# A change to a kernel

A Trainium2 kernel in Tile for eight cores. Each change is traced through the code before it is run; then its result is given, and at the end why.

## The inputs

From the reference program:

~~~python
kernel_name = 'mk_macaron_d1_jaxref_r2_a0cfcf'
_drawn_inputs = setup_float32
def setup_float32(seed: int=0):
    np.random.seed(seed)
    _w = jnp.asarray
    def _L0_attn_setup():
        import jax, jax.numpy as jnp
        import numpy as np
        import math
        B, T, E = (1, 1024, 512)
        H = 16
        D = E // H
        L = 64
        key = jax.random.key(0)
        ks = jax.random.split(key, 7)
        s = lambda fan: 1.0 / math.sqrt(fan)
        return {'hidden_states': jax.random.normal(ks[0], (B, T, E), dtype=jnp.float32), 'Wq': jax.random.normal(ks[1], (E, E), dtype=jnp.float32) * s(E), 'Wk_down': jax.random.normal(ks[2], (L, E), dtype=jnp.float32) * s(E), 'Wv_down': jax.random.normal(ks[3], (L, E), dtype=jnp.float32) * s(E), 'q_to_latent': jax.random.normal(ks[4], (H, D, L), dtype=jnp.float32) * s(D), 'v_up': jax.random.normal(ks[5], (H, L, D), dtype=jnp.float32) * s(L), 'Wout': jax.random.normal(ks[6], (E, E), dtype=jnp.float32) * s(E)}
    _L0_attn_in = _L0_attn_setup()
    def _L0_ffn_setup():
        import jax, jax.numpy as jnp
        import numpy as np
        CAPACITY_RATIO = 0.75
        key = jax.random.key(0)
        k1, k2, k3 = jax.random.split(key, 3)
        B, L, D = (4, 4096, 512)
        x = jax.random.normal(k1, (B, L, D), dtype=jnp.float32)
        w_router = jax.random.normal(k2, (D,), dtype=jnp.float32) * 0.02
        w_block = jax.random.normal(k3, (D, D), dtype=jnp.float32) * 0.02
        return {'x': x, 'w_router': w_router, 'w_block': w_block}
    _L0_ffn_in = _L0_ffn_setup()
    _d = {'L0_attn_hidden_states': _L0_attn_in['hidden_states'], 'L0_attn_Wq': _L0_attn_in['Wq'], 'L0_attn_Wk_down': _L0_attn_in['Wk_down'], 'L0_attn_Wv_down': _L0_attn_in['Wv_down'], 'L0_attn_q_to_latent': _L0_attn_in['q_to_latent'], 'L0_attn_v_up': _L0_attn_in['v_up'], 'L0_attn_Wout': _L0_attn_in['Wout'], 'L0_ffn_w_router': _L0_ffn_in['w_router'], 'L0_ffn_w_block': _L0_ffn_in['w_block']}
    _x0 = _d['L0_attn_hidden_states']
    _d['L0_attn_hidden_states'] = jax.random.normal(jax.random.fold_in(jax.random.key(0), 1), (8, 1024, 512), dtype=_x0.dtype)
    del _x0
    return _d
def setup_float32(seed=0):
    import zlib
    import numpy as np
    out = dict(_drawn_inputs(seed))
    spreads = {}
    factors = {}
    for name, (base, spread) in spreads.items():
        noise = np.random.default_rng([zlib.crc32(name.encode()), seed]).standard_normal(out[name].shape)
        drawn = base * np.exp(spread * noise) if base else spread * noise
        out[name] = jnp.asarray(drawn.astype(out[name].dtype))
    for name, factor in factors.items():
        out[name] = (out[name] * factor).astype(out[name].dtype)
    return out
def setup_inputs():
    return {k: jnp.asarray(v).astype(jnp.bfloat16) for k, v in setup_float32(0).items()}
~~~

## The kernel

This version passes the check below. Parts that the changes do not touch are left out, as marked.

~~~python
from concourse import bass, mybir
from concourse.libnrt import PhysicalAddress, get_dma_mask_from_physical, logical_to_physical_core_id
F = mybir.dt.float32
B = mybir.dt.bfloat16
AF = mybir.ActivationFunctionType
ALU = mybir.AluOpType
AX = mybir.AxisListType
PSUM = bass.MemoryType.PSUM
ET = mybir.EngineType
T, E, H, D, L = 1024, 512, 16, 32, 64
NT, KT_, NCH, CW = 8, 4, 4, 256
KSEL = 768
WARM0, WARM1 = 2.7, 4200
EPS = 1e-5
def input_shard_spec():
    return {"L0_attn_hidden_states": (("core_a", "core_b", "hbm"), None, None)}
QD = 5
POSTP = (20, 38, 50, 64)
POSTS = 22
class Sched:
    LAT = {"PE": 0.2, "ACT": 0.17, "DVE": 0.15, "POOL": 0.15, "SP": 2.2}
    SLOTS = {"ms": 2, "cx": 1, "lg3": 1, "lg2": 1, "s": 5}
    SWITCH = 0.108
    HOLD = {"PE": 0.5, "ACT": 0.6, "DVE": 0.6, "POOL": 0.6, "SP": 0.3}
    def __init__(self):
        self.ops, self.ready_keys, self.by_key = [], {}, {}
    def ext(self, key, t):
        self.ready_keys[key] = t
    def op(self, eng, cost, fn, r=(), w=(), alloc=None, free=None, prio=0.0, mode=0, cols=0):
        o = dict(eng=eng, cost=cost, fn=fn, r=list(r), w=list(w), alloc=alloc, free=list(free or ()), prio=prio, mode=mode, id=len(self.ops), cols=cols)
        for k in o["w"]:
            self.by_key.setdefault(k, []).append(o["id"])
        self.ops.append(o)
        return o
# ... lines 35 to 57 left out
        slots = {t: [0.0] * n for t, n in self.SLOTS.items()}
# ... lines 59 to 138 left out
def kernel(tc, ins, outs):
    nc = tc.nc
    V, S, G, PE, SP = nc.vector, nc.scalar, nc.gpsimd, nc.tensor, nc.sync
# ... lines 142 to 144 left out
    with tc.tile_pool(name="cst", bufs=1) as cst:
        wk_cm = tc.tile_pool(name="wk", bufs=2, reuse_waits="tile")
        wk = wk_cm.__enter__()
        psM_cm = tc.tile_pool(name="psM", bufs=1, space=PSUM, reuse_waits="tile")
        psM = psM_cm.__enter__()
        psS_cm = tc.tile_pool(name="psS", bufs=5, space=PSUM, reuse_waits="tile")
        ps = psS_cm.__enter__()
        su_cm = tc.tile_pool(name="su", bufs=1, reuse_waits="tile")
        su = su_cm.__enter__()
        x_sb = [su.tile([128, 2, E], B, name=f"x{i}") for i in range(4)]
        for i in range(4):
            SP.dma_start(out=x_sb[i][:], in_=x_d[0, i * 256:(i + 1) * 256, :].rearrange("(a p) d -> p a d", p=128))
        wb = wk.tile([128, KT_, E], B, name="wb", tag="x2", bufs=2)
        SP.dma_start(out=wb[:], in_=ins["L0_ffn_w_block"][:, :].rearrange("(k p) e -> p k e", p=128))
        wcol = cst.tile([128, KT_, 2], B, name="wcol")
        S.dma_start(out=wcol[:, :, 0], in_=ins["L0_ffn_w_router"][:].rearrange("(k p) -> p k", p=128))
        G.memset(wcol[:, :, 1], 1.0)
        q2l = su.tile([128, 4, L], B, name="q2l")
        S.dma_start(out=q2l[:], in_=ins["L0_attn_q_to_latent"][:, :, :].rearrange("h d l -> (h d) l").rearrange("(a p) l -> p a l", p=128))
        vup = cst.tile([128, H, D], B, name="vup")
        S.dma_start(out=vup[64:128, :, :], in_=ins["L0_attn_v_up"][:, :, :].rearrange("h l d -> l h d"))
        mhalf = cst.tile([128, 8], F, name="mhalf")
        V.memset(mhalf[:], -0.5)
        ones = cst.tile([128, 128], B, name="ones")
        V.memset(ones[:], 1.0)
        ident = cst.tile([128, 128], B, name="ident")
        G.affine_select(out=ident[:], in_=ones[:], compare_op=ALU.is_equal, fill=0.0, base=0, pattern=[[-1, 128]], channel_multiplier=1)
        identf = cst.tile([128, 128], F, name="identf")
        G.tensor_copy(out=identf[:], in_=ident[:])
        zeros = cst.tile([128, 240], B, name="zeros")
        V.memset(zeros[:], 0.0)
        onem = cst.tile([128, 128], B, name="onem")
        V.memset(onem[:], 1.0 / E)
        dum = cst.tile([128, 1], F, name="dum")
        S.activation(out=dum[:], in_=mhalf[:, 0:1], func=AF.Gelu_apprx_tanh)
        wc = cst.tile([128, KT_, E], B, name="wc")
        wqT = cst.tile([128, KT_, E], B, name="wqT")
        wlT = cst.tile([128, KT_, 128], B, name="wlT")
        q2lT = cst.tile([64, 512], B, name="q2lT")
        woT = cst.tile([128, 4, E], B, name="woT")
        x1 = [cst.tile([128, E], F, name=f"x1_{i}") for i in range(NT)]
        SP.dma_start_transpose(out=wlT[:, :, 0:64], in_=ins["L0_attn_Wk_down"][:, :])
        SP.dma_start_transpose(out=wlT[:, :, 64:128], in_=ins["L0_attn_Wv_down"][:, :])
        SP.dma_start_transpose(out=wqT[:], in_=ins["L0_attn_Wq"][:, :])
        SP.dma_start_transpose(out=woT[:], in_=ins["L0_attn_Wout"][:, :])
        s1 = cst.tile([128, NT], F, name="s1")
        s2 = cst.tile([128, NT], F, name="s2")
        srow2 = cst.tile([128, T], F, name="srow2")
        Gb = [cst.tile([128, NT, CW], B, name=f"Gb{c}") for c in range(NCH)]
        mine = [cst.tile([128, 2, E], B, name=f"mine{c}") for c in range(NCH)]
        Kc = [cst.tile([128, 4, CW], B, name=f"K{c}") for c in range(NCH)]
        Qc = [cst.tile([128, 4, CW], B, name=f"Q{c}") for c in range(NCH)]
        Vt = [cst.tile([128, H, 33], B, name=f"V{i}") for i in range(NT)]
        for i in range(NT):
            G.memset(Vt[i][:, :, 32:33], 1.0)
        yu = [cst.tile([128, 2, E], F, name=f"yu{c}") for c in range(NCH)]
        dl = [cst.tile([128, 2, E], B, name=f"dl{c}") for c in range(NCH)]
        recs = cst.tile([128, NCH, 4, 2, 4], F, name="recs")
        ms_cm = tc.manual_schedule(engines={ET.PE, ET.Activation, ET.DVE, ET.Pool, ET.SP})
        ms_cm.__enter__()
        tiles = {}
        cxb = psM.tile([128, 512], F, name="cxb", tag="cx")
        cxv = cxb[:, 0:264].rearrange("p (a j d) -> p a j d", a=2, j=4)
        sc = Sched()
        def mm(n, N):
            return n * max(N / 1950.0, 0.026)
        def dps(N):
            return 0.07 + 1.04e-3 * N
        def aps(N):
            return 0.06 + 0.835e-3 * N
        def evict(eng, out, in_):
            if eng == "ACT":
                S.copy(out=out, in_=in_)
            else:
                V.tensor_copy(out=out, in_=in_)
        def ecost(eng, N):
            return aps(N) if eng == "ACT" else dps(N)
        def pt(pool, shape, dt, key, tag, bufs=None):
            kw = {} if bufs is None else {"bufs": bufs}
            tiles[key] = pool.tile(shape, dt, name=key, tag=tag, **kw)
            return tiles[key]
        def wt(shape, dt, key, tag=None, bufs=None, pool=None):
            if key not in tiles:
                kw = {} if bufs is None else {"bufs": bufs}
                if tag is not None:
                    kw["tag"] = tag
                tiles[key] = (pool or wk).tile(shape, dt, name=key, **kw)
            return tiles[key]
        NBN = 6
        mv = cst.tile([128, NT, 2], F, name="mv1")
        ssq = cst.tile([128, NT], F, name="ssq")
        ve1 = cst.tile([128, NT], F, name="ve1")
        rstd1 = cst.tile([128, NT], F, name="rstd1")
        sumw = cst.tile([128, 1], F, name="sumw")
        tmp1 = cst.tile([128, NT], F, name="tmp1")
        cms = su.tile([128, E], B, name="cms")
        xT = [wk.tile([128, 2, KT_, 128], B, name=f"xT{i}", tag="cn" if i < 3 else "u", bufs=3 if i < 3 else 2) for i in range(4)]
        srow = su.tile([128, T], F, name="srow")
# ... lines 243 to 246 left out
        def f():
            wu = pt(ps, [128, 512], F, "wu", "s")
            for r in range(26):
                PE.matmul(wu[:, 0:128], lhsT=ones[:], rhs=ones[:], start=True, stop=True)
            dm = cxb[:, 264:504]
            PE.matmul(dm, lhsT=zeros[:, 0:128], rhs=zeros[:], start=True, stop=True)
        sc.op("PE", 2.6, f, alloc=("s", "wu"), free=["wu"], prio=-100)
        def scp_alloc():
            tiles["scp"] = cxb[:, 0:16].rearrange("p (a b) -> p a b", b=2)
        for i2 in range(4):
            def f(i2=i2):
                tp = pt(ps, [128, 2, KT_, 128], B, f"xtp{i2}", "s")
                for a in range(2):
                    for k in range(KT_):
                        PE.transpose(tp[:, a, k, :], x_sb[i2][:, a, k * 128:(k + 1) * 128], ident[:])
            sc.op("PE", 0.7, f, r=[f"x{i2}"], w=[f"xtp{i2}"], alloc=("s", f"xtp{i2}"), prio=-50 + i2)
            e = "ACT"
            def f(i2=i2, e=e):
                evict(e, xT[i2][:], tiles[f"xtp{i2}"][:])
            sc.op(e, ecost(e, 1024), f, r=[f"xtp{i2}"], w=[f"xT{i2}"], free=[f"xtp{i2}"], prio=-50 + i2)
            for a in range(2):
                i = i2 * 2 + a
                if i < NBN:
                    def f(i=i):
                        st = su.tile([128, 6], F, name=f"st1_{i}", tag="st", bufs=4)
                        V.bn_stats(out=st[:], in_=x_sb[i // 2][:, i % 2, :])
                        V.bn_aggr(out=mv[:, i, :], in_=st[:])
                    sc.op("DVE", 0.68, f, r=[f"x{i2}"], w=["mvA"], prio=-40 + i)
                else:
                    def f(i=i):
                        jk = su.tile([128, E], B, name=f"jk{i}", tag="jk", bufs=2)
                        S.activation(out=jk[:], in_=x_sb[i // 2][:, i % 2, :], func=AF.Square, accum_out=ssq[:, i:i + 1])
                    sc.op("ACT", 0.62, f, r=[f"x{i2}"], w=["ssq"], prio=-45 + i)
            def f(i2=i2):
                if i2 == 0:
                    scp_alloc()
                for a in range(2):
                    for k in range(KT_):
                        PE.matmul(tiles["scp"][:, i2 * 2 + a, :], lhsT=xT[i2][:, a, k, :], rhs=wcol[:, k, :], start=(k == 0), stop=(k == KT_ - 1))
            sc.op("PE", 0.3, f, r=[f"xT{i2}", "wcol"] + (["sc0"] if i2 else []), w=["scp"] + (["sc0"] if i2 == 0 else []), alloc=("cx", "scp") if i2 == 0 else None, prio=-60)
        def f():
            V.tensor_scalar(out=ve1[:, 0:NBN], in0=mv[:, 0:NBN, 1], scalar1=EPS, scalar2=None, op0=ALU.add)
        sc.op("DVE", 0.07, f, r=["mvA"], w=["ve1a"], prio=-30)
        def f():
            G.tensor_tensor(out=rstd1[:, 0:NBN], in0=ve1[:, 0:NBN], in1=mhalf[:, 0:NBN], op=ALU.pow)
        sc.op("POOL", 1.3, f, r=["ve1a"], w=["rstd1"], prio=-30)
        def f():
            swp = pt(psM, [128, 1], F, "swp", "ms", 2)
            for k in range(KT_):
                PE.matmul(swp[:], lhsT=wcol[:, k, 0:1].to_broadcast([128, 128]), rhs=ones[:, 0:1], start=(k == 0), stop=(k == KT_ - 1))
        sc.op("PE", 0.11, f, r=["wcol"], w=["swp"], alloc=("ms", "swp"), prio=-30)
        sc.op("DVE", 0.07, lambda: V.tensor_copy(out=sumw[:], in_=tiles["swp"][:]), r=["swp"], w=["sumw"], free=["swp"], prio=-30)
        def f():
            V.tensor_scalar(out=mv[:, NBN:, 0], in0=tiles["scp"][:, NBN:, 1], scalar1=1.0 / E, scalar2=None, op0=ALU.mult)
            V.tensor_tensor(out=mv[:, NBN:, 1], in0=mv[:, NBN:, 0], in1=mv[:, NBN:, 0], op=ALU.mult)
        sc.op("DVE", 0.2, f, r=["scp"], w=["mvB"], prio=-30)
        def f():
            V.scalar_tensor_tensor(out=ve1[:, NBN:], in0=ssq[:, NBN:], scalar=1.0 / E, in1=mv[:, NBN:, 1], op0=ALU.mult, op1=ALU.subtract)
            V.tensor_scalar(out=ve1[:, NBN:], in0=ve1[:, NBN:], scalar1=0.0, scalar2=EPS, op0=ALU.max, op1=ALU.add)
        sc.op("DVE", 0.2, f, r=["mvB", "ssq"], w=["ve1b"], prio=-30)
        def f():
            G.tensor_tensor(out=rstd1[:, NBN:], in0=ve1[:, NBN:], in1=mhalf[:, NBN:], op=ALU.pow)
        sc.op("POOL", 0.66, f, r=["ve1b"], w=["rstd1"], prio=-30)
        def f():
            V.tensor_scalar(out=tmp1[:], in0=mv[:, :, 0], scalar1=sumw[:, 0:1], scalar2=None, op0=ALU.mult)
            V.tensor_tensor(out=tmp1[:], in0=tiles["scp"][:, :, 0], in1=tmp1[:], op=ALU.subtract)
        sc.op("DVE", 0.28, f, r=["mvA", "mvB", "sumw", "scp"], w=["tmp1"], free=["scp"], prio=-30)
        sc.op("DVE", 0.1, lambda: V.tensor_tensor(out=s1[:], in0=tmp1[:], in1=rstd1[:], op=ALU.mult), r=["tmp1", "rstd1"], w=["s1"], prio=-30)
        def f():
            cm = pt(ps, [128, E], F, "cm", "s")
            for k in range(KT_):
                PE.matmul(cm[:], lhsT=onem[:], rhs=wb[:, k, :], start=(k == 0), stop=(k == KT_ - 1))
        sc.op("PE", 1.1, f, r=["wb"], w=["cm"], alloc=("s", "cm"), prio=-25, cols=2048)
        sc.op("ACT", 0.48, lambda: S.copy(out=cms[:], in_=tiles["cm"][:]), r=["cm"], w=["cms"], free=["cm"], prio=-25)
        for k in range(KT_):
            e = "POOL" if k < 2 else "DVE"
            sc.op(e, 1.1 if k < 2 else 0.34, lambda k=k, e=e: (G if e == "POOL" else V).tensor_tensor(out=wc[:, k, :], in0=wb[:, k, :], in1=cms[:], op=ALU.subtract),
                  r=["cms"], w=["wc"], prio=-20)
        def wtrans(key, dst, srcs, dep, prio, parts=128):
            def f():
                tq = pt(ps, [parts, E], B, "tw" + key, "s")
                for a in range(4):
                    PE.transpose(tq[:, a * 128:(a + 1) * 128], srcs[a], ident[:])
            sc.op("PE", 0.27, f, r=[dep], w=["tw" + key], alloc=("s", "tw" + key), prio=prio, cols=512)
            sc.op("ACT", 0.48, lambda: S.copy(out=dst, in_=tiles["tw" + key][:]), r=["tw" + key], w=[key], free=["tw" + key], prio=prio)
# ... lines 332 to 335 left out
            def f(h=h):
                rp = pt(ps, [128, 512], F, f"rpa{h}", "s")
                for i in range(4):
                    ii = h * 4 + i
                    PE.matmul(rp[:, i * 128:(i + 1) * 128], lhsT=s1[:, ii:ii + 1].to_broadcast([128, 128]), rhs=identf[:], start=True, stop=True)
# ... lines 341 to 343 left out
        for i in range(NT):
            p = -15 if i < 2 else -8
            for kk in range(2):
                def f(i=i, kk=kk):
                    hp = pt(ps, [128, E], F, f"h1_{i}", "s") if kk == 0 else tiles[f"h1_{i}"]
                    for k in (2 * kk, 2 * kk + 1):
                        PE.matmul(hp[:], lhsT=xT[i // 2][:, i % 2, k, :], rhs=wc[:, k, :], start=(k == 0), stop=(k == KT_ - 1))
                sc.op("PE", 0.53, f, r=[f"xT{i // 2}", "wc"] + ([f"h1a{i}"] if kk else []), w=[f"h1{'ab'[kk]}{i}"], alloc=("s", f"h1_{i}") if kk == 0 else None, prio=p + 0.1 * i, cols=1024)
            def f(i=i):
                g = wt([128, E], B, f"g1_{i}", "g1", 8, su)
                S.activation(out=g[:], in_=tiles[f"h1_{i}"][:], func=AF.Gelu_apprx_tanh, scale=rstd1[:, i:i + 1])
# ... lines 355 to 358 left out
            def fe():
                eq = wt([128, 2, 128], B, f"eq{pref}{c}", "eq", 4, pool)
                for a in range(2):
                    i = 2 * c + a
                    V.tensor_scalar(out=eq[:, a, :], in0=srow_[:, i * 128:(i + 1) * 128], scalar1=s_col[:, i:i + 1], scalar2=None, op0=ALU.is_equal)
            sc.op("DVE", 0.26, fe, r=need(c, [2 * c]), w=[f"eq0{pref}{c}"], prio=prio)
            def fm():
                eq = tiles[f"eq{pref}{c}"]
                G.affine_select(out=eq[:], in_=eq[:], compare_op=ALU.is_gt, fill=0.0, base=0, pattern=[[0, 2], [1, 128]], channel_multiplier=-1)
            sc.op("POOL", 0.36, fm, r=[f"eq0{pref}{c}"], w=[f"eq{pref}{c}"], prio=prio)
            for Jp in range(4):
                def f(Jp=Jp):
                    gg = g()
                    for J in (2 * Jp, 2 * Jp + 1):
                        w = min(max((J + 1) * 128 - o, 0), CW)
                        if w > 0:
                            V.tensor_scalar(out=gg[:, J, :w], in0=srow_[:, o:o + w], scalar1=s_col[:, J:J + 1], scalar2=None, op0=ALU.is_lt)
                        if w < CW:
                            V.tensor_scalar(out=gg[:, J, w:], in0=srow_[:, o + w:o + CW], scalar1=s_col[:, J:J + 1], scalar2=None, op0=ALU.is_le)
                sc.op("DVE", 0.42 if Jp != c else 0.5, f, r=need(c, [2 * Jp]), w=[f"G{pref}{c}_{Jp}"], prio=prio)
            def f():
                cnt = pt(psM, [128, 2], F, f"cnt{pref}{c}", "ms", 2)
                gg, eq = tiles[f"G{pref}{c}"], tiles[f"eq{pref}{c}"]
                for a in range(2):
                    for J in range(NT):
                        PE.matmul(cnt[:, a:a + 1], lhsT=gg[:, J, a * 128:(a + 1) * 128], rhs=ones[:, 0:1], start=(J == 0), stop=False)
                    PE.matmul(cnt[:, a:a + 1], lhsT=eq[:, a, :], rhs=ones[:, 0:1], start=False, stop=True)
            sc.op("PE", 0.48, f, r=[f"eq{pref}{c}"] + [f"G{pref}{c}_{j}" for j in range(4)], w=[f"cnt{pref}{c}"], alloc=("ms", f"cnt{pref}{c}"), prio=prio)
        def ffn1_out(c, prio):
            sl = slice(2 * c, 2 * c + 2)
            rank_ops("a", s1, srow, c, None, su, prio, lambda c_, J: ["s1", f"srow{c_ // 2}"], 2)
            a1 = su.tile([128, 2], F, name=f"a1{c}")
            c1 = su.tile([128, 2], F, name=f"c1{c}")
            c0 = su.tile([128, 2], F, name=f"c0{c}")
            def f():
                V.tensor_scalar(out=a1[:], in0=tiles[f"cnta{c}"][:], scalar1=KSEL - 0.5, scalar2=0.5, op0=ALU.is_lt, op1=ALU.mult)
                V.scalar_tensor_tensor(out=c1[:], in0=a1[:], scalar=0.5, in1=rstd1[:, sl], op0=ALU.subtract, op1=ALU.mult)
                V.tensor_tensor(out=c0[:], in0=c1[:], in1=mv[:, sl, 0], op=ALU.mult)
                V.tensor_scalar(out=c1[:], in0=c1[:], scalar1=-1.0, scalar2=1.0, op0=ALU.mult, op1=ALU.add)
            sc.op("DVE", 0.5, f, r=[f"cnta{c}", "rstd1"], w=[f"a1{c}"], free=[f"cnta{c}"], prio=prio)
            for a in range(2):
                i = 2 * c + a
                e = "DVE" if c == 0 else "POOL"
                def f(a=a, i=i, e=e):
                    y = wt([128, E], F, f"y1_{i}", "y1", 2, su)
                    (V if e == "DVE" else G).tensor_scalar(out=y[:], in0=x_sb[c][:, a, :], scalar1=c1[:, a:a + 1], scalar2=c0[:, a:a + 1], op0=ALU.mult, op1=ALU.add)
                sc.op(e, 0.4 if e == "DVE" else 0.75, f, r=[f"a1{c}"], w=[f"y{i}"], prio=prio)
                def f(a=a, i=i):
                    V.scalar_tensor_tensor(out=x1[i][:], in0=tiles[f"g1_{i}"][:], scalar=a1[:, a:a + 1], in1=tiles[f"y1_{i}"][:], op0=ALU.mult, op1=ALU.add)
                sc.op("DVE", 0.66, f, r=[f"y{i}", f"g1_{i}"], w=[f"x1_{i}"], prio=prio)
        def stat_ops(key, c, ap, dep, prio):
            for j in range(2):
                def f(j=j):
                    mv_ = wt([128, 2, 2], F, f"mv{key}{c}", "mv", 4)
                    st = wk.tile([128, 6], F, name=f"st{key}{c}{j}", tag="st", bufs=4)
                    V.bn_stats(out=st[:], in_=ap(j))
                    V.bn_aggr(out=mv_[:, j, :], in_=st[:])
                    ve = wt([128, 2], F, f"ve{key}{c}", "ve", 4)
                    V.tensor_scalar(out=ve[:, j:j + 1], in0=mv_[:, j, 1:2], scalar1=EPS, scalar2=None, op0=ALU.add)
                sc.op("DVE", 0.78, f, r=dep(j), w=[f"st{key}{c}{j}"], prio=prio)
            def f():
                rs = wt([128, 2], F, f"rs{key}{c}", "rs", 4)
                G.tensor_tensor(out=rs[:], in0=tiles[f"ve{key}{c}"][:], in1=mhalf[:, 0:2], op=ALU.pow)
            sc.op("POOL", 0.67, f, r=[f"st{key}{c}0", f"st{key}{c}1"], w=[f"rs{key}{c}"], prio=prio)
        def tr_ops(key, src, dep, prio, eng="DVE"):
            if eng == "SP":
                for a in range(2):
                    def f(a=a):
                        xt = wt([128, KT_, 2, 128], B, f"xt{key}", "xt", 4)
                        SP.dma_start_transpose(out=xt[:, :, a, :], in_=src()[:, a, :])
                    sc.op("SP", 1.17, f, r=dep(a), w=[f"xt{key}", f"xt{key}{a}"], prio=prio)
                return
            for a in range(2):
                def f(a=a):
                    tp = pt(psM, [128, KT_, 128], B, f"tp{key}{a}", "ms", 2)
                    for k in range(KT_):
                        PE.transpose(tp[:, k, :], src()[:, a, k * 128:(k + 1) * 128], ident[:])
                sc.op("PE", 0.27, f, r=dep(a), w=[f"tp{key}{a}"], alloc=("ms", f"tp{key}{a}"), prio=prio, cols=512)
                def f(a=a):
                    xt = wt([128, KT_, 2, 128], B, f"xt{key}", "xt", 4)
                    evict(eng, xt[:, :, a, :], tiles[f"tp{key}{a}"][:])
                sc.op(eng, ecost(eng, 512), f, r=[f"tp{key}{a}"], w=[f"xt{key}", f"xt{key}{a}"], free=[f"tp{key}{a}"], prio=prio)
        def qkv(c, prio, eng="DVE", teng="SP"):
            stat_ops("l", c, lambda j: x1[2 * c + j][:], lambda j: [f"x1_{2 * c + j}"], prio)
            for j in range(2):
                def f(j=j):
                    xa = wt([128, 2, E], B, f"xa{c}", "xa", 2)
                    V.tensor_scalar(out=xa[:, j, :], in0=x1[2 * c + j][:], scalar1=tiles[f"mvl{c}"][:, j, 0:1], scalar2=tiles[f"rsl{c}"][:, j:j + 1], op0=ALU.subtract, op1=ALU.mult)
                sc.op("DVE", 0.46, f, r=[f"rsl{c}"], w=[f"xa{c}{j}"], prio=prio)
            tr_ops(f"a{c}", lambda: tiles[f"xa{c}"], lambda a: [f"xa{c}{a}"], prio, teng)
            xt = lambda k: tiles[f"xta{c}"][:, k, :, :].rearrange("p a b -> p (a b)")
            def f():
                lp = pt(psM, [128, CW], F, f"lp{c}", "ms", 2)
                for k in range(KT_):
                    PE.matmul(lp[:], lhsT=wlT[:, k, :], rhs=xt(k), start=(k == 0), stop=(k == KT_ - 1))
            sc.op("PE", mm(4, 256), f, r=[f"xta{c}", "wlT"], w=[f"lp{c}"], alloc=("ms", f"lp{c}"), prio=prio, cols=1024)
            def f():
                lat = wt([128, CW], B, f"lat{c}", "lat", 2)
                evict("DVE", lat[:], tiles[f"lp{c}"][:])
            sc.op("DVE", dps(256), f, r=[f"lp{c}"], w=[f"lat{c}"], free=[f"lp{c}"], prio=prio)
            for hq in range(2):
                for a in range(2):
                    def f(hq=hq, a=a):
                        qp = pt(psM, [128, 2, CW], F, f"qp{c}{hq}", "ms", 2) if a == 0 else tiles[f"qp{c}{hq}"]
                        q = hq * 2 + a
                        for k in range(KT_):
                            PE.matmul(qp[:, a, :], lhsT=wqT[:, k, q * 128:(q + 1) * 128], rhs=xt(k), start=(k == 0), stop=(k == KT_ - 1))
                    sc.op("PE", mm(4, 256), f, r=[f"xta{c}"] + wqk + ([f"qp{c}{hq}0"] if a else []), w=[f"qp{c}{hq}{a}"], alloc=("ms", f"qp{c}{hq}") if a == 0 else None, prio=prio + hq, cols=1024)
                sc.op("DVE", dps(512), lambda hq=hq: evict("DVE", Qc[c][:, 2 * hq:2 * hq + 2, :], tiles[f"qp{c}{hq}"][:]), r=[f"qp{c}{hq}1"], w=[f"Q{c}_{hq}"], free=[f"qp{c}{hq}"], prio=prio + hq)
                def f(hq=hq):
                    kp = pt(psM, [128, 2, CW], F, f"kp{c}{hq}", "ms", 2)
                    for a in range(2):
                        q = hq * 2 + a
                        PE.matmul(kp[:, a, :], lhsT=q2lT[:, q * 128:(q + 1) * 128], rhs=tiles[f"lat{c}"][0:64, :], start=True, stop=True)
                sc.op("PE", mm(2, 256), f, r=[f"lat{c}", "q2lT"], w=[f"kp{c}{hq}"], alloc=("ms", f"kp{c}{hq}"), prio=prio + hq, cols=256)
                sc.op(eng, ecost(eng, 512), lambda hq=hq: evict(eng, Kc[c][:, 2 * hq:2 * hq + 2, :], tiles[f"kp{c}{hq}"][:]), r=[f"kp{c}{hq}"], w=[f"K{c}_{hq}"], free=[f"kp{c}{hq}"], prio=prio + hq)
            for j in range(2):
                def f(j=j):
                    vp = pt(psM, [128, E], F, f"vp{c}{j}", "ms", 2)
                    PE.matmul(vp[:], lhsT=tiles[f"lat{c}"][64:128, j * 128:(j + 1) * 128], rhs=vup[64:128, :, :].rearrange("p h d -> p (h d)"), start=True, stop=True)
                sc.op("PE", mm(1, 512), f, r=[f"lat{c}", "vup"], w=[f"vp{c}{j}"], alloc=("ms", f"vp{c}{j}"), prio=prio + 1, cols=256)
                sc.op(eng, ecost(eng, 512), lambda j=j: evict(eng, Vt[2 * c + j][:, :, 0:32], tiles[f"vp{c}{j}"][:].rearrange("p (h d) -> p h d", d=32)), r=[f"vp{c}{j}"], w=[f"V{2 * c + j}"], free=[f"vp{c}{j}"], prio=prio + 1)
        def post(c, prio, st):
            x2 = lambda: wt([128, 2, E], F, f"x2_{c}", "x2", 2)
            if c < NCH - 1:
                tr_ops(f"c{c}", lambda: tiles[f"cn{c}"], lambda a: [f"cn{c}_{q}" for q in range(4)], prio, "SP")
                cT = lambda: tiles[f"xtc{c}"]
                ck = f"xtc{c}"
            else:
                cT = lambda: wt([128, 4, 2, 128], B, f"cT{c}", "cT", 1)
                ck = f"cT{c}"
                for q in range(4):
                    def f(q=q):
                        tp = pt(psM, [128, 2, 128], B, f"ctp{c}{q}", "ms", 2)
                        for a in range(2):
                            PE.transpose(tp[:, a, :], tiles[f"cn{c}"][:, a, q * 128:(q + 1) * 128], ident[:])
                    sc.op("PE", mm(2, 128), f, r=[f"cn{c}_{q}"], w=[f"ctp{c}{q}"], alloc=("ms", f"ctp{c}{q}"), prio=prio, cols=256)
                    sc.op("DVE", dps(256), lambda q=q: evict("DVE", cT()[:, q, :, :], tiles[f"ctp{c}{q}"][:]), r=[f"ctp{c}{q}"], w=[f"cT{c}"], free=[f"ctp{c}{q}"], prio=prio)
            for j in range(2):
                for qq in range(2):
                    def f(j=j, qq=qq):
                        op = pt(psM, [128, E], F, f"op{c}{j}", "ms", 2) if qq == 0 else tiles[f"op{c}{j}"]
                        for q in (2 * qq, 2 * qq + 1):
                            PE.matmul(op[:], lhsT=cT()[:, q, j, :], rhs=woT[:, q, :], start=(q == 0), stop=(q == 3))
                    sc.op("PE", mm(2, 512), f, r=[ck] + wok + ([f"op{c}{j}0"] if qq else []), w=[f"op{c}{j}{qq}"], alloc=("ms", f"op{c}{j}") if qq == 0 else None, prio=prio + 1 * st, cols=1024)
                sc.op("DVE", dps(512), lambda j=j: V.tensor_tensor(out=x2()[:, j, :], in0=tiles[f"op{c}{j}"][:], in1=x1[2 * c + j][:], op=ALU.add), r=[f"op{c}{j}1", f"x1_{2 * c + j}"], w=[f"x2_{c}{j}"], free=[f"op{c}{j}"], prio=prio + 1 * st)
            stat_ops("f", c, lambda j: x2()[:, j, :], lambda j: [f"x2_{c}{j}"], prio + 1 * st)
            for j in range(2):
                def f(j=j):
                    if j == 0:
                        rh = wt([128, 2], F, f"rh{c}", "rh", 2)
                        V.tensor_scalar(out=rh[:], in0=tiles[f"rsf{c}"][:], scalar1=0.5, scalar2=None, op0=ALU.mult)
                    xn = wt([128, 2, E], B, f"xn{c}", "xn", 2)
                    V.tensor_scalar(out=xn[:, j, :], in0=x2()[:, j, :], scalar1=tiles[f"mvf{c}"][:, j, 0:1], scalar2=tiles[f"rh{c}"][:, j:j + 1], op0=ALU.subtract, op1=ALU.mult)
                sc.op("DVE", 0.5, f, r=[f"rsf{c}"] + ([f"xn{c}0"] if j else []), w=[f"xn{c}{j}"], prio=prio + 2 * st)
            tr_ops(f"b{c}", lambda: tiles[f"xn{c}"], lambda a: [f"xn{c}{a}"], prio + 2 * st, "SP" if c < NCH - 1 else "DVE")
            def f():
                sp_ = pt(psM, [128, 2, 2], F, f"sp{c}", "ms", 2)
                for j in range(2):
                    for k in range(KT_):
                        PE.matmul(sp_[:, j, :], lhsT=tiles[f"xtb{c}"][:, k, j, :], rhs=wcol[:, k, :], start=(k == 0), stop=(k == KT_ - 1))
            sc.op("PE", 0.22, f, r=[f"xtb{c}"], w=[f"sp{c}"], alloc=("ms", f"sp{c}"), prio=prio + 2 * st)
            sc.op("DVE", 0.07, lambda: V.tensor_copy(out=s2[:, 2 * c:2 * c + 2], in_=tiles[f"sp{c}"][:, :, 0]), r=[f"sp{c}"], w=[f"s2_{c}"], free=[f"sp{c}"], prio=prio + 2 * st)
            hq = lambda: wt([128, 2, E], B, f"hq{c}", "hq", 2)
            u = lambda: wt([128, 2, E], B, f"u{c}", "u", 2)
            for j in range(2):
                for kk in range(2):
                    def f(j=j, kk=kk):
                        hp = pt(psM, [128, E], F, f"h2_{c}{j}", "ms", 2) if kk == 0 else tiles[f"h2_{c}{j}"]
                        for k in (2 * kk, 2 * kk + 1):
                            PE.matmul(hp[:], lhsT=tiles[f"xtb{c}"][:, k, j, :], rhs=wc[:, k, :], start=(k == 0), stop=(k == KT_ - 1))
                    sc.op("PE", mm(2, 512), f, r=[f"xtb{c}{j}"] + ([f"h2_{c}{j}0"] if kk else []), w=[f"h2_{c}{j}{kk}"], alloc=("ms", f"h2_{c}{j}") if kk == 0 else None, prio=prio + 3 * st, cols=1024)
                sc.op("DVE", dps(512), lambda j=j: V.tensor_scalar(out=hq()[:, j, :], in0=tiles[f"h2_{c}{j}"][:], scalar1=0.5, scalar2=None, op0=ALU.mult), r=[f"h2_{c}{j}1"], w=[f"hq{c}{j}"], free=[f"h2_{c}{j}"], prio=prio + 3 * st)
                sc.op("POOL", 1.11, lambda j=j: G.tensor_tensor(out=u()[:, j, :], in0=hq()[:, j, :], in1=hq()[:, j, :], op=ALU.mult), r=[f"hq{c}{j}"], w=[f"sq{c}{j}"], prio=prio + 3 * st)
                def f(j=j):
                    V.tensor_scalar(out=u()[:, j, :], in0=u()[:, j, :], scalar1=64 * 0.044715 * 0.7978845608, scalar2=4 * 0.7978845608, op0=ALU.mult, op1=ALU.add)
                    V.tensor_tensor(out=u()[:, j, :], in0=u()[:, j, :], in1=hq()[:, j, :], op=ALU.mult)
                sc.op("DVE", 0.6, f, r=[f"sq{c}{j}"], w=[f"z{c}{j}"], prio=prio + 4 * st)
                sc.op("POOL", 1.11, lambda j=j: G.tensor_tensor(out=yu[c][:, j, :], in0=x2()[:, j, :], in1=tiles[f"xn{c}"][:, j, :], op=ALU.add), r=[f"xn{c}{j}"], w=[f"yu{c}{j}"], prio=prio + 5 * st)
            sc.op("ACT", 0.95, lambda: S.activation(out=u()[:], in_=u()[:], func=AF.Tanh), r=[f"z{c}0", f"z{c}1"], w=[f"t{c}"], prio=prio + 4 * st)
            def f():
                V.scalar_tensor_tensor(out=u()[:], in0=u()[:], scalar=1.0, in1=hq()[:], op0=ALU.add, op1=ALU.mult)
                V.tensor_tensor(out=dl[c][:], in0=u()[:], in1=tiles[f"xn{c}"][:], op=ALU.subtract)
            sc.op("DVE", 1.75, f, r=[f"t{c}", f"xn{c}0", f"xn{c}1"], w=[f"dl{c}"], prio=prio + 4 * st)
        psL_box = []
        def psL():
            if not psL_box:
                psS_cm.__exit__(None, None, None)
                psL_cm = tc.tile_pool(name="psL", bufs=1, space=PSUM, reuse_waits="tile")
                psL_box.append((psL_cm, psL_cm.__enter__()))
            return psL_box[0][1]
        slot = 0
        first_slot = {}
        chunks = []
        for c in range(NCH):
            first_slot[c] = slot
            units = []
# ... lines 556 to 572 left out
        def group(c, g, cap, k):
# ... lines 574 to 581 left out
            def f():
                lg = pt(psL(), [128, cap, 512], F, f"lg_{k}", f"lg{cap}")
                for b in range(2):
                    for u, (q, sp, j) in enumerate(g):
                        N = 128 if (dg[u] and b) else CW
                        PE.matmul(lg[:, u, b * CW:b * CW + N], lhsT=Kc[sp][32 * j:32 * j + 32, q, b * 128:(b + 1) * 128],
                                  rhs=Qc[c][32 * j:32 * j + 32, q, CW - N:CW], start=True, stop=True)
# ... lines 589 to 595 left out
                def f(u0=u0, u1=u1, w=w):
                    p = wt([128, cap, 512], B, f"p_{k}", f"p{cap}", 3)
                    S.activation(out=p[:, u0:u1, :w], in_=tiles[f"lg_{k}"][:, u0:u1, :w], func=AF.Exp, scale=0.125)
# ... lines 599 to 602 left out
                    def f(u0=u0, u1=u1):
                        v = tiles[f"p_{k}"][:, u0:u1, :].rearrange("p n (b w) -> p n b w", w=256)[:, :, :, 0:128]
                        G.affine_select(out=v, in_=v, pattern=[[0, u1 - u0], [0, 2], [1, 128]], compare_op=ALU.is_ge, fill=0.0, base=0, channel_multiplier=-1)
# ... lines 606 to 617 left out
                def f(q=q, us=us, first=first):
                    cx = cxv
                    p = tiles[f"p_{k}"]
                    for b in range(2):
                        for u, sp, j in us:
                            for tt in range(2):
                                if dg[u] and b and not tt:
                                    continue
                                o = b * CW + (0 if (dg[u] and b) else tt * 128)
                                PE.matmul(cx[:, tt, j, :], lhsT=p[:, u, o:o + 128], rhs=Vt[2 * sp + b][:, 4 * q + j, :],
                                          start=first, stop=True, skip_group_check=True)
                                first = False
# ... lines 630 to 634 left out
                    def f(q=q):
                        cn = wt([128, 2, E], B, f"cn{c}", "cn", 3)
                        cx = cxv
                        V.reciprocal(out=recs[:, c, q, :, :], in_=cx[:, :, :, 32])
                        V.tensor_tensor(out=cn[:, :, q * 128:(q + 1) * 128].rearrange("p a (j d) -> p a j d", d=32), in0=cx[:, :, :, 0:32],
                                        in1=recs[:, c, q, :, :].unsqueeze(3).to_broadcast([128, 2, 4, 32]), op=ALU.mult)
                    sc.op("DVE", 0.5, f, r=[f"cxd{c}{q}"], w=[f"cn{c}_{q}"], free=[f"cx{c}_{q}"], prio=k * 10 + 20)
        eqb = {}
        def topk2(m, prio):
            def f():
                rp = pt(psM, [128, CW], F, f"rpb{m}", "ms", 2)
                for a in range(2):
                    i = 2 * m + a
                    PE.matmul(rp[:, a * 128:(a + 1) * 128], lhsT=s2[:, i:i + 1].to_broadcast([128, 128]), rhs=identf[:], start=True, stop=True)
            sc.op("PE", 0.53, f, r=[f"s2_{m}"], w=[f"rpb{m}"], alloc=("ms", f"rpb{m}"), prio=prio)
            sc.op("DVE", dps(256), lambda: evict("DVE", srow2[:, m * CW:(m + 1) * CW], tiles[f"rpb{m}"][:]), r=[f"rpb{m}"], w=[f"srow2_{m}"], free=[f"rpb{m}"], prio=prio)
            def cmp(c, J):
                o = c * CW
                w = min(max((J + 1) * 128 - o, 0), CW)
                if w > 0:
                    V.tensor_scalar(out=Gb[c][:, J, :w], in0=srow2[:, o:o + w], scalar1=s2[:, J:J + 1], scalar2=None, op0=ALU.is_lt)
                if w < CW:
                    V.tensor_scalar(out=Gb[c][:, J, w:], in0=srow2[:, o + w:o + CW], scalar1=s2[:, J:J + 1], scalar2=None, op0=ALU.is_le)
            def f():
                eq = wt([128, 2, 128], B, f"eqb{m}", f"eqb{m}", 1, cst)
                for a in range(2):
                    i = 2 * m + a
                    V.tensor_scalar(out=eq[:, a, :], in0=srow2[:, i * 128:(i + 1) * 128], scalar1=s2[:, i:i + 1], scalar2=None, op0=ALU.is_equal)
            sc.op("DVE", 0.26, f, r=[f"srow2_{m}"], w=[f"eq0b{m}"], prio=prio + 0.1)
            def f():
                eq = tiles[f"eqb{m}"]
                G.affine_select(out=eq[:], in_=eq[:], compare_op=ALU.is_gt, fill=0.0, base=0, pattern=[[0, 2], [1, 128]], channel_multiplier=-1)
            sc.op("POOL", 0.36, f, r=[f"eq0b{m}"], w=[f"eqb{m}"], prio=prio)
            for c in range(m):
                sc.op("DVE", 0.42, lambda c=c: [cmp(c, J) for J in (2 * m, 2 * m + 1)], r=[f"s2_{m}", f"srow2_{c}"], w=[f"Gb{c}"], prio=prio + 0.2)
            for Jp in range(m + 1):
                sc.op("DVE", 0.42 if Jp < m else 0.53, lambda Jp=Jp: [cmp(m, J) for J in (2 * Jp, 2 * Jp + 1)], r=[f"srow2_{m}"], w=[f"Gb{m}"], prio=prio + 0.3)
        def mix(c, prio):
            def f():
                cnt = pt(psM, [128, 2], F, f"cntb{c}", "ms", 2)
                eq = tiles[f"eqb{c}"]
                for a in range(2):
                    for J in range(NT):
                        PE.matmul(cnt[:, a:a + 1], lhsT=Gb[c][:, J, a * 128:(a + 1) * 128], rhs=ones[:, 0:1], start=(J == 0), stop=False)
                    PE.matmul(cnt[:, a:a + 1], lhsT=eq[:, a, :], rhs=ones[:, 0:1], start=False, stop=True)
            sc.op("PE", 0.48, f, r=[f"Gb{c}", f"eqb{c}"], w=[f"cntb{c}"], alloc=("ms", f"cntb{c}"), prio=prio)
            def f():
                sel = wt([128, 2], F, f"sel{c}", f"sel{c}", 1, cst)
                V.tensor_scalar(out=sel[:], in0=tiles[f"cntb{c}"][:], scalar1=KSEL - 0.5, scalar2=None, op0=ALU.is_lt)
            sc.op("DVE", 0.1, f, r=[f"cntb{c}"], w=[f"sel{c}"], free=[f"cntb{c}"], prio=prio)
            for a in range(2):
                sc.op("DVE", 0.66, lambda a=a: V.scalar_tensor_tensor(out=mine[c][:, a, :], in0=dl[c][:, a, :], scalar=tiles[f"sel{c}"][:, a:a + 1], in1=yu[c][:, a, :], op0=ALU.mult, op1=ALU.add),
                      r=[f"sel{c}", f"dl{c}", f"yu{c}{a}"], w=[f"mine{c}{a}"], prio=prio)
        ffn1_out(0, -30)
        qkv(0, -28, "ACT", "ACT")
        ffn1_out(1, -20)
        qkv(1, -5, "ACT")
        for c in (2, 3):
            ffn1_out(c, first_slot[c] * 10 - 10 * QD - 1)
            qkv(c, first_slot[c] * 10 - 10 * QD)
        for gk in chunks:
            group(*gk)
        for c in range(NCH):
            post(c, POSTP[c] * 10, POSTS)
        for c in range(NCH):
            topk2(c, (POSTP[c] + 14) * 10 if c < NCH - 1 else 680)
            mix(c, 690 + c)
        def keep_warm():
            PE.matmul(cxb[:, 264:504], lhsT=zeros[:, 0:128], rhs=zeros[:], start=False, stop=True, skip_group_check=True)
        sc.run(dummy=(0.124, 240, WARM0, keep_warm), warm=WARM1)
        psL_box[0][0].__exit__(None, None, None)
        ms_cm.__exit__(None, None, None)
# ... lines 707 to 709 left out
        tl_cm = tc.tile_pool(name="tl", bufs=1, reuse_waits="tile")
        tl_ = tl_cm.__enter__()
        every = [tl_.tile([128, 8, 2, E], B, name=f"ev{c}") for c in range(NCH)]
        with tc.collective(replica_groups=[list(range(8))], shared_outs=[e[:] for e in every], sems=NCH) as cc:
            for arm in tc.SwitchCoreId([mybir.EngineType.Pool, mybir.EngineType.SP], n=128):
                rank = arm.logical % 8
                root = arm.logical - rank
                dst = logical_to_physical_core_id(root, arm.node_id_4)
                pa = PhysicalAddress.from_phys(dst, node_id=arm.node_id_4)
                if rank != 0:
                    mask = get_dma_mask_from_physical(arm.pa.phys, dst)
                    for c in range(NCH):
                        cc.remote_dma(every[c][:, rank, :, :].rearrange("p a d -> p (a d)"), mine[c][:].rearrange("p a d -> p (a d)"),
                                      remote_sem=cc.sems[c], pid=pa.pnc, routing_id=pa.rid, dma_engine_mask=mask)
                else:
                    cc.wait_entry_barrier(synchronizes=[e[:] for e in every])
                    n = sum(bin(get_dma_mask_from_physical(logical_to_physical_core_id(root + r, arm.node_id_4), dst)).count("1") for r in range(1, 8))
                    for c in range(NCH):
                        SP.dma_start(out=out[0, c * 256:(c + 1) * 256, :].rearrange("(a p) d -> p a d", p=128), in_=mine[c][:])
                    for c in range(NCH):
# ... lines 730 to 734 left out
~~~

## The check

Each version is built for the chip and then run in the instruction-level simulator with its race detector on. The run must end, and the outputs must be finite and agree with the reference within bounds. A version can fail by a data race, a semaphore race, a deadlock, NaN or inf, wrong values, a read of memory that it has not written, or a refusal by the build. The simulator fills memory that was never written with NaN and refuses most reads of bytes that still belong to an earlier tile. Tile gives a tile its slot at its first write; tiles of one tag take their slots in the order in which the code first writes them, while other ready work may be reordered; a deadlock over slots is found when the kernel is built.

## Change 1, to the kernel above

~~~diff
--- before.py
+++ after.py
@@ -15,13 +15,14 @@
 def input_shard_spec():
     return {"L0_attn_hidden_states": (("core_a", "core_b", "hbm"), None, None)}
 QD = 5
-POSTP = (20, 38, 50, 64)
-POSTS = 22
+POSTP = (100, 102, 104, 64)
+POSTS = 5
+POSTF = (2000, 2010, 2020, 1990)
 class Sched:
     LAT = {"PE": 0.2, "ACT": 0.17, "DVE": 0.15, "POOL": 0.15, "SP": 2.2}
     SLOTS = {"ms": 2, "cx": 1, "lg3": 1, "lg2": 1, "s": 5}
     SWITCH = 0.108
-    HOLD = {"PE": 0.5, "ACT": 0.6, "DVE": 0.6, "POOL": 0.6, "SP": 0.3}
+    HOLD = {"PE": 0.25, "ACT": 0.6, "DVE": 0.6, "POOL": 0.6, "SP": 0.3}
     def __init__(self):
         self.ops, self.ready_keys, self.by_key = [], {}, {}
     def ext(self, key, t):
@@ -478,7 +479,7 @@
                     PE.matmul(vp[:], lhsT=tiles[f"lat{c}"][64:128, j * 128:(j + 1) * 128], rhs=vup[64:128, :, :].rearrange("p h d -> p (h d)"), start=True, stop=True)
                 sc.op("PE", mm(1, 512), f, r=[f"lat{c}", "vup"], w=[f"vp{c}{j}"], alloc=("ms", f"vp{c}{j}"), prio=prio + 1, cols=256)
                 sc.op(eng, ecost(eng, 512), lambda j=j: evict(eng, Vt[2 * c + j][:, :, 0:32], tiles[f"vp{c}{j}"][:].rearrange("p (h d) -> p h d", d=32)), r=[f"vp{c}{j}"], w=[f"V{2 * c + j}"], free=[f"vp{c}{j}"], prio=prio + 1)
-        def post(c, prio, st):
+        def post(c, prio, st, pf):
             x2 = lambda: wt([128, 2, E], F, f"x2_{c}", "x2", 2)
             if c < NCH - 1:
                 tr_ops(f"c{c}", lambda: tiles[f"cn{c}"], lambda a: [f"cn{c}_{q}" for q in range(4)], prio, "SP")
@@ -527,19 +528,19 @@
                         hp = pt(psM, [128, E], F, f"h2_{c}{j}", "ms", 2) if kk == 0 else tiles[f"h2_{c}{j}"]
                         for k in (2 * kk, 2 * kk + 1):
                             PE.matmul(hp[:], lhsT=tiles[f"xtb{c}"][:, k, j, :], rhs=wc[:, k, :], start=(k == 0), stop=(k == KT_ - 1))
-                    sc.op("PE", mm(2, 512), f, r=[f"xtb{c}{j}"] + ([f"h2_{c}{j}0"] if kk else []), w=[f"h2_{c}{j}{kk}"], alloc=("ms", f"h2_{c}{j}") if kk == 0 else None, prio=prio + 3 * st, cols=1024)
-                sc.op("DVE", dps(512), lambda j=j: V.tensor_scalar(out=hq()[:, j, :], in0=tiles[f"h2_{c}{j}"][:], scalar1=0.5, scalar2=None, op0=ALU.mult), r=[f"h2_{c}{j}1"], w=[f"hq{c}{j}"], free=[f"h2_{c}{j}"], prio=prio + 3 * st)
-                sc.op("POOL", 1.11, lambda j=j: G.tensor_tensor(out=u()[:, j, :], in0=hq()[:, j, :], in1=hq()[:, j, :], op=ALU.mult), r=[f"hq{c}{j}"], w=[f"sq{c}{j}"], prio=prio + 3 * st)
+                    sc.op("PE", mm(2, 512), f, r=[f"xtb{c}{j}"] + ([f"h2_{c}{j}0"] if kk else []), w=[f"h2_{c}{j}{kk}"], alloc=("ms", f"h2_{c}{j}") if kk == 0 else None, prio=pf, cols=1024)
+                sc.op("DVE", dps(512), lambda j=j: V.tensor_scalar(out=hq()[:, j, :], in0=tiles[f"h2_{c}{j}"][:], scalar1=0.5, scalar2=None, op0=ALU.mult), r=[f"h2_{c}{j}1"], w=[f"hq{c}{j}"], free=[f"h2_{c}{j}"], prio=pf)
+                sc.op("POOL", 1.11, lambda j=j: G.tensor_tensor(out=u()[:, j, :], in0=hq()[:, j, :], in1=hq()[:, j, :], op=ALU.mult), r=[f"hq{c}{j}"], w=[f"sq{c}{j}"], prio=pf)
                 def f(j=j):
                     V.tensor_scalar(out=u()[:, j, :], in0=u()[:, j, :], scalar1=64 * 0.044715 * 0.7978845608, scalar2=4 * 0.7978845608, op0=ALU.mult, op1=ALU.add)
                     V.tensor_tensor(out=u()[:, j, :], in0=u()[:, j, :], in1=hq()[:, j, :], op=ALU.mult)
-                sc.op("DVE", 0.6, f, r=[f"sq{c}{j}"], w=[f"z{c}{j}"], prio=prio + 4 * st)
-                sc.op("POOL", 1.11, lambda j=j: G.tensor_tensor(out=yu[c][:, j, :], in0=x2()[:, j, :], in1=tiles[f"xn{c}"][:, j, :], op=ALU.add), r=[f"xn{c}{j}"], w=[f"yu{c}{j}"], prio=prio + 5 * st)
-            sc.op("ACT", 0.95, lambda: S.activation(out=u()[:], in_=u()[:], func=AF.Tanh), r=[f"z{c}0", f"z{c}1"], w=[f"t{c}"], prio=prio + 4 * st)
+                sc.op("DVE", 0.6, f, r=[f"sq{c}{j}"], w=[f"z{c}{j}"], prio=pf + 1)
+                sc.op("POOL", 1.11, lambda j=j: G.tensor_tensor(out=yu[c][:, j, :], in0=x2()[:, j, :], in1=tiles[f"xn{c}"][:, j, :], op=ALU.add), r=[f"xn{c}{j}"], w=[f"yu{c}{j}"], prio=pf + 2)
+            sc.op("ACT", 0.95, lambda: S.activation(out=u()[:], in_=u()[:], func=AF.Tanh), r=[f"z{c}0", f"z{c}1"], w=[f"t{c}"], prio=pf + 1)
             def f():
                 V.scalar_tensor_tensor(out=u()[:], in0=u()[:], scalar=1.0, in1=hq()[:], op0=ALU.add, op1=ALU.mult)
                 V.tensor_tensor(out=dl[c][:], in0=u()[:], in1=tiles[f"xn{c}"][:], op=ALU.subtract)
-            sc.op("DVE", 1.75, f, r=[f"t{c}", f"xn{c}0", f"xn{c}1"], w=[f"dl{c}"], prio=prio + 4 * st)
+            sc.op("DVE", 1.75, f, r=[f"t{c}", f"xn{c}0", f"xn{c}1"], w=[f"dl{c}"], prio=pf + 1)
         psL_box = []
         def psL():
             if not psL_box:
@@ -695,9 +696,9 @@
         for gk in chunks:
             group(*gk)
         for c in range(NCH):
-            post(c, POSTP[c] * 10, POSTS)
+            post(c, POSTP[c] * 10, POSTS, POSTF[c])
         for c in range(NCH):
-            topk2(c, (POSTP[c] + 14) * 10 if c < NCH - 1 else 680)
+            topk2(c, 1500 if c < NCH - 1 else 680)
             mix(c, 690 + c)
         def keep_warm():
             PE.matmul(cxb[:, 264:504], lhsT=zeros[:, 0:128], rhs=zeros[:], start=False, stop=True, skip_group_check=True)
~~~

### Trace

1. The diff, hunk by hunk.
 - `POSTP` goes from (20, 38, 50, 64) to (100, 102, 104, 64), and `POSTS` from 22 to 5. These set the priorities of every op in `post`.
 - `POSTF = (2000, 2010, 2020, 1990)` is new.
 - `HOLD["PE"]` goes from 0.5 to 0.25, which changes the PE order only.
 - `post` takes `pf`. The ops of `h2`, `hq`, `sq`, `z`, `yu`, `t` and `dl` get `pf`, `pf + 1` or `pf + 2`. These touch tags `hq`, `u`, `xn`, `x2` (two slots each), `xt`, `ms`, and the constants `wc`, `yu[c]` and `dl[c]`.
 - The call passes `POSTF[c]`, and `topk2(c)` for c < 3 moves to 1500. This touches `s2`, `srow2`, `Gb` and `eqb`, and tag `ms` through `rpb`.
 No shape, operand, semaphore or pool size changes.

2. Names and operands. `pf` is bound by the new signature and `POSTF[c]` has four entries for NCH = 4. Every changed `sc.op` keeps its engine and function body. No new operand exists, so legality and space stay as they were.

3. What the priorities control. The kernel sits inside `tc.manual_schedule(engines={PE, Activation, DVE, Pool, SP})`, and the functions issue instructions when `sc.run` calls them. `run` is left out. In the printed calls a smaller number goes first: -100 is the warm-up, and groups carry priorities like `k * 10 + 20`. `SLOTS = {"ms": 2, "cx": 1, "lg3": 1, "lg2": 1, "s": 5}` lists PSUM tags only. The SBUF tags `xn`, `x2`, `hq`, `u`, `cn` and `xt` are not there, and the ops that write them pass no `alloc`. From the printed lines, only priorities and data keys keep the order on DVE compatible with those slots.

4. New numbers per chunk (before, then after).
 - `xn{c}` write, `prio + 2 * st`: before 244, 424, 544, 684; after 1010, 1030, 1050, 650.
 - `x2_{c}` write, `prio + st`: before 222, 402, 522, 662; after 1005, 1025, 1045, 645.
 - `hq`: before 266, 446, 566, 706; after 2000, 2010, 2020, 1990.
 - tanh and `dl`: before 288, 468, 588, 728; after 2001, 2011, 2021, 1991.
 - `yu`: before 310, 490, 610, 750; after 2002, 2012, 2022, 1992.

5. Question: can the third `xn` be written while two slots remain held? The first write is `xn = wt([128, 2, E], B, f"xn{c}", "xn", 2)` followed by `V.tensor_scalar(out=xn[:, j, :], ...)`, on DVE. A last reader is `V.tensor_tensor(out=dl[c][:], in0=u()[:], in1=tiles[f"xn{c}"][:], op=ALU.subtract)`, also on DVE. `xn0` therefore frees its slot only after the `dl0` op. Before the change, `dl0` at 288 preceded `xn2` at 544 and `dl1` at 468 preceded `xn3` at 684, so two slots sufficed in priority order. After it, `xn2` at 1050 ranks far ahead of `dl0` at 2001 and `dl1` at 2011. `xn3` at 650 ranks ahead of them all. The priority guard is gone and the order is reversed.

6. Could readiness put `dl0` ahead anyway? Its chain is `xn0`, two SP transposes (`LAT["SP"]` 2.2), `h2_0` on PE at 2000, `hq0`, `sq0` on Pool (1.11 each), `z0`, then tanh on ACT at 2001, then `dl0` (1.75). The tanh competes with the exps of the groups, all at much lower numbers. An exp over three 512-column units costs about 0.06 + 0.000835 × 1536 = 1.34 in `aps`. PE work for such a group is at most roughly six 256-column matmuls at about 0.13, plus the small context ones, or about 1.1 to 1.2. ACT is thus the busier engine, and `HOLD["ACT"]` of 0.6 suggests keeping it for a more urgent op that is nearly ready. A tanh at 2001 would tend to wait until the exps run out. Lines of `group` and `run` are left out, so the exact gaps are unknown.

7. The other branch: post work mostly delayed until attention ends. Then `post(3)` at 640 goes first and writes `xn3`, while `xn0`, `xn1` and `xn2` at 1010, 1030 and 1050 still precede every h2 op at 1990 and later. With four `xn` tiles on two slots, some third `xn` write again tends to reach DVE before any `dl`. Only a schedule in which ACT and PE gaps complete a whole pf chain early, for one chunk and then again for another, escapes.

8. Consequence. Suppose DVE order is xn0, xn1, xn2, ..., dl0. The write of `xn2` waits for a slot of tag `xn`. The slot of `xn0` waits for `dl0`, and that of `xn1` for `dl1`. Both stand behind `xn2` in the same DVE queue, whose order is strict FIFO as the Trainium skill's PSUM page states. That is a cycle, and slot cycles are found at build time.

9. `x2`, same question. The last reader is `yu` on Pool at 2002 and up, needing `xn0` from DVE. Pool is lightly loaded, so `yu0` can fill in early once `xn0` exists. However, `x2_2` (1045) could be ready while `xn0` awaits `rsf0`, since x2 needs only `op2`. This is a possible cycle, less likely than that of `xn`.

10. `hq` and `u`. `hq2` at 2020 ranks after `dl0` at 2001. But if tanh0 is starved while PE has gaps, `hq2` can go first and then waits on `hq0`, held until the `dl0` op. A further possible cycle of the same kind.

11. `cn` and `xt`. `cn` has three slots. `cn3` needs the SP transposes of `cn0`, which depend on `cn0` alone plus an `xt` slot. `xt` has four slots, and `xtc0` is held until `op0` on PE at 1005. SP is mostly free, so this may hold; nothing decisive is printed.

12. `topk2(3)` at 680. Its ops `[cmp(m, J) for J in (2 * Jp, 2 * Jp + 1)]` for Jp = 0..2 read `s2[:, J:J + 1]` with only `r=[f"srow2_{m}"]`. The writers of those columns, `s2_0..2`, now carry 1010, 1030 and 1050, against 244, 424 and 544 before. If chunks 0..2 lag behind chunk 3, unwritten `s2` columns are read. Chunk 3's own post chain is long and comes last, so gap filling may still put them first. This fault is possible, and a build-time cycle would precede it.

13. Data keys elsewhere. `mine` needs `dl`, `yu` and `sel`; `mix` needs `Gb` and `eqb`; these keys are unchanged, so the output reads stay behind their producers. The PSUM `ms` tiles keep their `alloc` and `free`.

14. Weighing. The reversed order of `xn` writes and `dl` reads on one in-order engine with two slots is the strongest fault; it arises whether chunks 0..2 fill gaps or wait. It would show at build, before the possible unwritten `s2` read. The remaining doubt is the unseen `run`, which might find gaps for tanh. The forecast is a deadlock over slots of `xn`.

Verdict before the run: it deadlocks (chance of passing: 22 in 100).

### Result

The version deadlocked.

~~~text
concourse.bass_interp.DeadlockException: Deadlock detected!
Tile xn2_2095 (needed by I-2096, InstTensorScalarPtr from kernel.py::513) is waiting for a slot of tag 'xn' of pool 'wk' (bufs=2); all of that tag's slots are held by xn0_1628, xn1_1763.
Tile h2_10_2164 (needed by I-2165, InstMatmult from kernel.py::530) is waiting for a slot of tag 'ms' of pool 'psM' (bufs=2); all of that tag's slots are held by h2_01_2097, rpb1_2077.
If the tiles on a line above must be live at the same time, raise bufs= for their tag or give some of them another tag.
Core 0, ins I-2103, InstTensorScalarPtr from kernel.py::513 deadlocked waiting for instruction I-2096, InstTensorScalarPtr from kernel.py::513 to start in instruction I-2103
Core 0, ins I-2105, InstDmaTransposeAnt from kernel.py::429 deadlocked waiting for instruction I-2096, InstTensorScalarPtr from kernel.py::513 to complete in instruction I-2105
Core 0, ins I-2122, InstTensorCopy from kernel.py::220 deadlocked waiting for instruction I-2103, InstTensorScalarPtr from kernel.py::513 to start in instruction I-2122
Core 0, ins I-2130, InstTensorScalarPtr from kernel.py::663 deadlocked waiting for instruction I-2122, InstTensorCopy from kernel.py::220 to complete in instruction I-2130
Core 0, ins I-2131, InstTensorScalarPtr from kernel.py::663 deadlocked waiting for instruction I-2122, InstTensorCopy from kernel.py::220 to complete in instruction I-2131
Core 0, ins I-2131, InstTensorScalarPtr from kernel.py::663 deadlocked waiting for instruction I-2130, InstTensorScalarPtr from kernel.py::663 to start in instruction I-2131
Core 0, ins I-2142, InstTensorScalarPtr from kernel.py::658 deadlocked waiting for instruction I-2122, InstTensorCopy from kernel.py::220 to complete in instruction I-2142
Core 0, ins I-2142, InstTensorScalarPtr from kernel.py::658 deadlocked waiting for instruction I-2131, InstTensorScalarPtr from kernel.py::663 to start in instruction I-2142
[cut]
~~~

## Trying a fix

Step 5 found it: I-2096, the third `xn` write, waits on DVE for `xn0_1628` and `xn1_1763`, whose `dl` reads stand behind it. `x2`, `hq` and `u` (steps 9, 10) share the slip; step 12's `s2` keys are missing. Existing `dl`, `yu` and `mine` can hold three of the four.

~~~diff
--- before.py
+++ after.py
@@ -240,5 +240,5 @@
         tmp1 = cst.tile([128, NT], F, name="tmp1")
         cms = su.tile([128, E], B, name="cms")
-        xT = [wk.tile([128, 2, KT_, 128], B, name=f"xT{i}", tag="cn" if i < 3 else "u", bufs=3 if i < 3 else 2) for i in range(4)]
+        xT = [wk.tile([128, 2, KT_, 128], B, name=f"xT{i}", tag="cn" if i < 3 else "u", bufs=3 if i < 3 else 4) for i in range(4)]
         srow = su.tile([128, T], F, name="srow")
         for i in range(4):
@@ -481,5 +481,5 @@
                 sc.op(eng, ecost(eng, 512), lambda j=j: evict(eng, Vt[2 * c + j][:, :, 0:32], tiles[f"vp{c}{j}"][:].rearrange("p (h d) -> p h d", d=32)), r=[f"vp{c}{j}"], w=[f"V{2 * c + j}"], free=[f"vp{c}{j}"], prio=prio + 1)
         def post(c, prio, st, pf):
-            x2 = lambda: wt([128, 2, E], F, f"x2_{c}", "x2", 2)
+            x2 = lambda: yu[c]
             if c < NCH - 1:
                 tr_ops(f"c{c}", lambda: tiles[f"cn{c}"], lambda a: [f"cn{c}_{q}" for q in range(4)], prio, "SP")
@@ -510,5 +510,5 @@
                         rh = wt([128, 2], F, f"rh{c}", "rh", 2)
                         V.tensor_scalar(out=rh[:], in0=tiles[f"rsf{c}"][:], scalar1=0.5, scalar2=None, op0=ALU.mult)
-                    xn = wt([128, 2, E], B, f"xn{c}", "xn", 2)
+                    xn = tiles[f"xn{c}"] = dl[c]
                     V.tensor_scalar(out=xn[:, j, :], in0=x2()[:, j, :], scalar1=tiles[f"mvf{c}"][:, j, 0:1], scalar2=tiles[f"rh{c}"][:, j:j + 1], op0=ALU.subtract, op1=ALU.mult)
                 sc.op("DVE", 0.5, f, r=[f"rsf{c}"] + ([f"xn{c}0"] if j else []), w=[f"xn{c}{j}"], prio=prio + 2 * st)
@@ -521,6 +521,6 @@
             sc.op("PE", 0.22, f, r=[f"xtb{c}"], w=[f"sp{c}"], alloc=("ms", f"sp{c}"), prio=prio + 2 * st)
             sc.op("DVE", 0.07, lambda: V.tensor_copy(out=s2[:, 2 * c:2 * c + 2], in_=tiles[f"sp{c}"][:, :, 0]), r=[f"sp{c}"], w=[f"s2_{c}"], free=[f"sp{c}"], prio=prio + 2 * st)
-            hq = lambda: wt([128, 2, E], B, f"hq{c}", "hq", 2)
-            u = lambda: wt([128, 2, E], B, f"u{c}", "u", 2)
+            hq = lambda: mine[c]
+            u = lambda: wt([128, 2, E], B, f"u{c}", "u", 4)
             for j in range(2):
                 for kk in range(2):
@@ -541,5 +541,5 @@
                 V.scalar_tensor_tensor(out=u()[:], in0=u()[:], scalar=1.0, in1=hq()[:], op0=ALU.add, op1=ALU.mult)
                 V.tensor_tensor(out=dl[c][:], in0=u()[:], in1=tiles[f"xn{c}"][:], op=ALU.subtract)
-            sc.op("DVE", 1.75, f, r=[f"t{c}", f"xn{c}0", f"xn{c}1"], w=[f"dl{c}"], prio=pf + 1)
+            sc.op("DVE", 1.75, f, r=[f"t{c}", f"xn{c}0", f"xn{c}1", f"yu{c}0", f"yu{c}1"], w=[f"dl{c}"], prio=pf + 1)
         psL_box = []
         def psL():
@@ -670,5 +670,5 @@
                 sc.op("DVE", 0.42, lambda c=c: [cmp(c, J) for J in (2 * m, 2 * m + 1)], r=[f"s2_{m}", f"srow2_{c}"], w=[f"Gb{c}"], prio=prio + 0.2)
             for Jp in range(m + 1):
-                sc.op("DVE", 0.42 if Jp < m else 0.53, lambda Jp=Jp: [cmp(m, J) for J in (2 * Jp, 2 * Jp + 1)], r=[f"srow2_{m}"], w=[f"Gb{m}"], prio=prio + 0.3)
+                sc.op("DVE", 0.42 if Jp < m else 0.53, lambda Jp=Jp: [cmp(m, J) for J in (2 * Jp, 2 * Jp + 1)], r=[f"srow2_{m}", f"s2_{Jp}"], w=[f"Gb{m}"], prio=prio + 0.3)
         def mix(c, prio):
             def f():
~~~

`xn`, `x2` and `hq` no longer take slots, and four `u` slots serve all chunks once `xT3` is read. Two tags of 4 KiB go and `u` grows by 4 KiB, so space does not grow. The new `yu` keys keep `dl` from overwriting `xn` early; `mine` already follows `dl`. The `s2` keys order the ranks. The remaining risk is a slot cycle in `cn`, `xt`, `mv` or `rs` under the unseen `run`, which seems the smaller likelihood. Chance of passing: 80 in 100.

The patched version passed the check.

The run confirms that the patched version, not run on a chip, builds and passes. The patch cures the fault: three buffers per chunk replace the slots, and the new priorities stay. Given up is an overlap, as `dl` now waits for `yu` on Pool. The `u`, `x2`, `hq` and `s2` hunks are not proven alone. `wb` still asks for two slots of tag `x2`, where one would do.

## Why change 1 failed

The rule is from the code and the message: with `bufs=2`, the first write of a third tile must come after the last read of an earlier one. The Trainium skill adds that VectorE's queue is strict FIFO. Before the change, of what is printed only priorities favoured that order, 288 for `dl0` against 544 for `xn2`; no printed data key kept it, and `SLOTS` lists no `xn`. The message bears out the reversal: by their numbers `h2_01_2097` and `h2_10_2164` come after `xn2_2095`, and `dl0` and `dl1` need them through `hq` and the tanh.

On a chip. The build stops while the instructions are being ordered, so no program exists and nothing reaches a chip.

The trace in hindsight. The forecast was right. Steps 5 and 8 decided it. Step 9 is false where it puts `yu` "at 2002 and up": chunk 3's is 1990 + 2 = 1992, as step 4 has it. Step 1 is false where it says that `POSTP` and `POSTS` set the priorities of every op in `post`: after the change the ops from `h2` to `dl` take theirs from `POSTF`. The claim in step 1 that `HOLD["PE"]` "changes the PE order only" is unsupported: `run` is left out, and ops on other engines become ready by what PE has done. Steps 6 and 7 rested on the left-out `run` and `group`; the result settles their doubt, since no early gap let `dl0` ahead of `xn2`. The doubts over `x2` (step 9) and `hq` (step 10) were not run alone; the patched version takes both off their slots. It also adds the `s2` keys that step 12 found missing.

To carry over. When priorities in a manually ordered kernel are moved, compare for each SBUF tag, counting tiles in the order of their first writes, the first write of each tile after the first `bufs` with the last uses of the tiles before it, where those uses are on the same engine or need a later op of that engine, and check whether data keys or only the old priorities let one of the slots come free by then.
